# A change to a kernel

A Trainium2 kernel in Tile for eight cores. Each change is traced through the code before it is run; then its result is given, and at the end why.

## The inputs

From the reference program:

~~~python
kernel_name = 'mk_audio_tower_d1_tok_audfeat512_r4_a30714'
~~~

The reference program's inputs, by name, type and shape, before any split over the cores:

~~~text
x: bfloat16 [64, 375, 128]
L0_tok_W: bfloat16 [128, 2048]
L0_tok_b: bfloat16 [128]
L0_attn_w_qkv: bfloat16 [128, 384]
L0_attn_w_out: bfloat16 [128, 128]
L0_attn_b_out: bfloat16 [128]
L0_ffn_w1: bfloat16 [64, 128, 256]
L0_ffn_b1: bfloat16 [64, 256]
L0_ffn_w2: bfloat16 [64, 256, 128]
L0_ffn_b2: bfloat16 [64, 128]
L0_ffn_router_w: bfloat16 [128, 64]
L0_ffn_router_b: bfloat16 [64]
~~~

## The kernel

This version passes the check below.

~~~python
import numpy as np
import ml_dtypes
from concourse import mybir
BF = mybir.dt.bfloat16
F32 = mybir.dt.float32
AF = mybir.ActivationFunctionType
OP = mybir.AluOpType
AX = mybir.AxisListType
NP = 4
NT = 46
TOK = 368
E = 64
H = 256
D = 128
def input_shard_spec():
    return {"x": (("core_a", "core_b", "hbm"), None, None)}
def _consts():
    bf = ml_dtypes.bfloat16
    ident = np.eye(128, dtype=np.float32)
    kmask = np.zeros((128, 8, NT), np.float32)
    for h in range(8):
        kmask[16 * h:16 * h + 16, h, :] = 0.25
    vmask = np.zeros((128, 34), np.float32)
    vmask[0:46, 0:16] = 1.0
    vmask[46:92, 16:32] = 1.0
    vmask[0:46, 32] = 1.0
    vmask[46:92, 33] = 1.0
    sel = np.eye(128, dtype=np.float32)
    sel[127, :] = -1.0
    sel[:, 127] = 0.0
    allc = np.concatenate([ident, sel, kmask.reshape(128, -1), vmask], axis=1)
    return allc.astype(bf)
def kernel(tc, ins, outs):
    nc = tc.nc
    x, out = ins["x"], outs[0]
    ctab = nc.inline_tensor(_consts(), name="ctab")
    NC_ = 256 + 8 * NT + 34
    NEV = 16
    ET = mybir.EngineType
    GT = 184
    CE = 16
    dcomb = [nc.dram_tensor(f"dcomb{g}", [E, GT], BF) for g in range(2)]
    with tc.sbuf_pool(name="big", bufs=1) as big, tc.sbuf_pool(name="wk", bufs=2) as wk, \
            tc.manual_schedule(engines={ET.PE, ET.Activation, ET.DVE, ET.Pool}):
        cst = big.tile([128, NC_], BF, name="cst")
        ident = cst[:, 0:128]
        sel = cst[:, 128:256]
        kmask = cst[:, 256:256 + 8 * NT]
        vmask = cst[:, 256 + 8 * NT:NC_]
        X = big.tile([96, NP, 8, 128], BF, name="X")
        xT = [big.tile([128, 1032], BF, name=f"xT{j}") for j in range(NP)]
        xTv = [t[:, 0:1024].rearrange("d (r s m) -> d r s m", r=8, s=2) for t in xT]
        xf = x[:, :, :].flatten().rearrange("(r d) -> r d", d=128)
        Wsb = big.tile([128, 2048], BF, name="Wsb")
        wqkv = big.tile([128, 384], BF, name="wqkv")
        wout = big.tile([128, 128], BF, name="wout")
        brow = big.tile([1, 2, 128], BF, name="brow")
        rw = big.tile([128, E], BF, name="rw")
        rbrow = big.tile([1, E], BF, name="rbrow")
        rlast = big.tile([1, E], BF, name="rlast")
        b2sb = big.tile([E, D], BF, name="b2sb")
        w1 = big.tile([128, E, H], BF, name="w1")
        w2 = big.tile([128, E, 2, D], BF, name="w2")
        w1d, w2d, b1d = ins["L0_ffn_w1"], ins["L0_ffn_w2"], ins["L0_ffn_b1"]
        def xrows(b, n):
            return xf[375 * b:375 * b + n, :].rearrange("(m r) d -> m (r d)", r=8)
        def load_x1(s, j):
            nc.sync.dma_start(out=X[48 * s:48 * s + 48, j].rearrange("m r d -> m (r d)"), in_=xrows(2 * j + s, 384))
        wz = big.tile([128, 512], BF, name="wz")
        nc.vector.memset(wz[:], 0.0)
        nc.vector.memset(X[64:96, 3, :, :], 0.0)
        nc.scalar.dma_start(out=cst[:, 0:128], in_=ctab[:, 0:128])
        nc.scalar.dma_start(out=Wsb[:, 0:1024], in_=ins["L0_tok_W"][:, 0:1024])
        nc.scalar.dma_start(out=Wsb[:, 1024:2048], in_=ins["L0_tok_W"][:, 1024:2048])
        nc.scalar.dma_start(out=cst[:, 128:NC_], in_=ctab[:, 128:NC_])
        for j in range(3):
            load_x1(0, j)
            load_x1(1, j)
        load_x1(0, 3)
        nc.sync.dma_start(out=X[48:80, 3].rearrange("m r d -> m (r d)"), in_=xrows(7, 256))
        nc.sync.dma_start(out=X[80:94, 3].rearrange("m r d -> m (r d)"),
                          in_=xf[2625 + 256:2625 + 368, :].rearrange("(m r) d -> m (r d)", r=8))
        nc.sync.dma_start(out=X[94:95, 3, 0:7].rearrange("m r d -> m (r d)"),
                          in_=xf[2625 + 368:3000, :].rearrange("(m r) d -> m (r d)", r=7))
        nc.gpsimd.dma_start(out=brow[:, 0], in_=ins["L0_tok_b"][:].unsqueeze(0))
        nc.gpsimd.dma_start(out=brow[:, 1], in_=ins["L0_attn_b_out"][:].unsqueeze(0))
        nc.gpsimd.dma_start(out=rlast[:], in_=ins["L0_ffn_router_w"][127:128, :])
        nc.gpsimd.dma_start(out=rbrow[:], in_=ins["L0_ffn_router_b"][:].unsqueeze(0))
        nc.gpsimd.dma_start(out=wqkv[:], in_=ins["L0_attn_w_qkv"][:, :])
        nc.gpsimd.dma_start(out=rw[:], in_=ins["L0_ffn_router_w"][:, :])
        nc.gpsimd.dma_start(out=wout[:], in_=ins["L0_attn_w_out"][:, :])
        nc.gpsimd.dma_start(out=b2sb[:], in_=ins["L0_ffn_b2"][:, :])
        nc.sync.dma_start(out=w1[127:128, :, :], in_=b1d[:, :].unsqueeze(0))
        lbs = {}
        NS = 6
        def load_w1(k, eng):
            sl = slice(8 * k, 8 * k + 8)
            lb = wk.tile([128, 8, H], BF, name="lb", bufs=4)
            lbs[k] = lb
            if 8 * k < NEV:
                eng.dma_start(out=lb[:], in_=w1d[sl].rearrange("e d h -> d e h"))
            else:
                eng.dma_start(out=w1[0:112, sl], in_=w1d[sl, 0:112, :].rearrange("e d h -> d e h"))
                eng.dma_start(out=w1[112:127, sl], in_=w1d[sl, 112:127, :].rearrange("e d h -> d e h"))
                eng.dma_start(out=lb[:], in_=w1d[sl, 127:128, :].rearrange("e d h -> d e h").to_broadcast([128, 8, H]))
        def load_w2(k, eng):
            sl = slice(8 * k, 8 * k + 8)
            eng.dma_start(out=w2[:, sl], in_=w2d[sl].rearrange("e (p c) d -> p e c d", c=2))
        for k in range(NS):
            load_w1(k, nc.sync)
            if k == 2:
                for q in range(3):
                    load_w2(q, nc.sync)
            elif k > 2:
                load_w2(k, nc.sync)
        nc.scalar.preload_act_table_set("natural_log_exp_and_others")
        ones = big.tile([1, 128], BF, name="ones")
        nc.vector.memset(ones[:], 1.0)
        x2 = [big.tile([128, 2, 128], BF, name=f"x2_{g}") for g in range(2)]
        eps = big.tile([128, 1], F32, name="eps")
        nc.vector.memset(eps[:], 1e-5)
        mhalf = big.tile([128, 2], F32, name="mhalf")
        nc.vector.memset(mhalf[:], -0.5)
        for j in range(NP):
            nc.vector.memset(xT[j][:, 0:1024].rearrange("d (a m) -> d a m", m=64)[:, :, 48:64], 0.0)
            nc.vector.memset(xT[j][:, 1024:1032], 0.0)
        for g in range(2):
            nc.vector.memset(x2[g][:, :, 127:128], 1.0)
        Vbd = [big.tile([92, 2, 2, 4, 34], BF, name=f"Vbd{g}") for g in range(2)]
        rwp = big.tile([128, E], BF, name="rwp")
        x2T = [big.tile([128, 2, 2, NT], BF, name=f"x2T{g}") for g in range(2)]
        hb = [big.tile([128, 2, 128], BF, name=f"hb{g}") for g in range(2)]
        WT = big.tile([128, 16, 128], BF, name="WT")
        combT = [big.tile([E, 2, 2 * NT], BF, name=f"combT{g}") for g in range(2)]
        ysb = [big.tile([128, GT], BF, name=f"ysb{g}") for g in range(2)]
        osb = [big.tile([92, 2 * D], BF, name=f"osb{g}") for g in range(2)]
        every = [big.tile([92, 8, 2 * D], BF, name=f"every{g}") for g in range(2)]
        nsub = [NEV // 4]
        nev = [0]
        def w1_sub(n=1):
            for _ in range(n):
                i = nsub[0]
                if i >= 16:
                    return
                sl = slice(4 * i, 4 * i + 4)
                nc.gpsimd.tensor_tensor(w1[0:127, sl], w1[0:127, sl], lbs[i // 2][0:127, 4 * (i % 2):4 * (i % 2) + 4],
                                        op=OP.subtract)
                nsub[0] += 1
        with tc.psum_pool(name="ph", bufs=1) as ph:
            hpt = [ph.tile([128, 512], F32, name=f"hps{g}") for g in range(2)]
            hps = [hpt[j // 2][:, 128 * (j % 2):128 * (j % 2) + 128] for j in range(NP)]
            y = hpt[0][:].rearrange("p (g t) -> p g t", g=2)[:, :, 0:GT]
            T = [dict(), dict()]
            wt = [None]
            def warm(n, w=128):
                for _ in range(n):
                    nc.tensor.matmul(wt[0][:, 0:w], wz[:, 0:128], wz[:, 0:w], start=True, stop=True,
                                     skip_group_check=True)
            pools = [None, None]
            def ptile(g, shape, dt=F32):
                return pools[g].tile(shape, dt, name="p", tag="p")
            def stats(g, nm):
                mv = wk.tile([128, 2, 2], F32, name=nm + "v", bufs=2)
                st = wk.tile([128, 2, 6], F32, name=nm + "s", bufs=2)
                for a in range(2):
                    nc.vector.bn_stats(st[:, a], hps[2 * g + a])
                for a in range(2):
                    nc.vector.bn_aggr(mv[:, a], st[:, a])
                T[g]["mv"] = mv
            def rstd(g, nm):
                r1 = wk.tile([128, 2], F32, name=nm + "m", bufs=2)
                nc.scalar.activation(r1[:], T[g]["mv"][:, :, 1], AF.Ln, bias=eps[:])
                r2 = wk.tile([128, 2], F32, name=nm + "e", bufs=2)
                nc.scalar.activation(r2[:], r1[:], AF.Exp, scale=-0.5)
                T[g]["rs"] = r2
            def EV(n=1):
                for _ in range(n):
                    i = nev[0]
                    if 2 * i >= NEV:
                        return
                    pe = ptile(1, [128, 512])
                    nc.tensor.matmul(pe[:], sel, lbs[i // 4][:, 2 * (i % 4):2 * (i % 4) + 2].rearrange("p e h -> p (e h)"),
                                     start=True, stop=True)
                    nc.scalar.copy(w1[0:127, 2 * i:2 * i + 2].rearrange("p e h -> p (e h)"), pe[0:127, :])
                    nev[0] += 1
            def rstd_pool(g, nm):
                r1 = wk.tile([128, 2], F32, name=nm + "m", bufs=2)
                nc.gpsimd.tensor_scalar(r1[:], T[g]["mv"][:, :, 1], 1e-5, None, op0=OP.add)
                r2 = wk.tile([128, 2], F32, name=nm + "e", bufs=2)
                nc.gpsimd.tensor_tensor(r2[:], r1[:], mhalf[:], op=OP.pow)
                T[g]["rs"] = r2
            def xpose_w(i):
                pt = ptile(0, [128, 4, 128], BF)
                Wv = Wsb[:].rearrange("e (d p) -> e p d", p=16)
                for q in range(4):
                    nc.tensor.transpose(pt[:, q], Wv[:, 4 * i + q, :], ident[:, :])
                if i % 2 == 1:
                    nc.scalar.copy(WT[:, 4 * i:4 * i + 4], pt[:])
                else:
                    nc.vector.tensor_copy(WT[:, 4 * i:4 * i + 4], pt[:])
            def s_x(j):
                g = j // 2
                pt = ptile(g, [128, 8, 96], BF)
                for r in range(8):
                    nc.tensor.transpose(pt[:, r], X[:, j, r, :], ident[0:96, 0:96])
                pv = pt[:].rearrange("d r (s m) -> d r s m", s=2)
                if j == 0:
                    nc.vector.tensor_copy(xTv[j][:, :, :, 0:48], pv)
                else:
                    nc.scalar.copy(xTv[j][:, :, :, 0:48], pv)
                nc.vector.memset(xTv[j][:, 7, :, 46:47], 0.0)
            def s_patch(g):
                for j in (2 * g, 2 * g + 1):
                    nc.tensor.matmul(hps[j], ones[:], brow[:, 0], start=(j % 2 == 0), stop=False, skip_group_check=True)
                    for p in range(16):
                        o = 128 * (p % 8) + p // 8
                        nc.tensor.matmul(hps[j], xT[j][:, o:o + 128], WT[:, p], start=False, stop=(p == 15),
                                         skip_group_check=True)
            def s_ln1(g):
                stats(g, "a")
            def s_rs1(g):
                rstd(g, "a")
            def s_hn(g):
                hn = wk.tile([128, 2, 128], BF, name="hn", bufs=2)
                for a in range(2):
                    nc.vector.tensor_scalar(hn[:, a], hps[2 * g + a], T[g]["mv"][:, a, 0:1], T[g]["rs"][:, a:a + 1],
                                            op0=OP.subtract, op1=OP.mult)
                T[g]["hn"] = hn
            def s_hnT(g):
                pt = ptile(g, [128, 2, 128], BF)
                for a in range(2):
                    nc.tensor.transpose(pt[:, a], T[g]["hn"][:, a], ident[:, :])
                hnT = wk.tile([128, 4, 64], BF, name="hnT", bufs=2)
                nc.scalar.copy(hnT[:].rearrange("p s n -> p (s n)"), pt[:].rearrange("p a n -> p (a n)"))
                T[g]["hnT"] = hnT
            def s_qk(g):
                hf = T[g]["hnT"][:].rearrange("p s n -> p (s n)")
                pq = ptile(g, [128, 2, 256])
                nc.tensor.matmul(pq[:, 1], wqkv[:, 128:256], hf, start=True, stop=True)
                nc.tensor.matmul(pq[:, 0], wqkv[:, 0:128], hf, start=True, stop=True)
                kT = wk.tile([128, 4, 64], BF, name="kT", bufs=2)
                nc.scalar.copy(kT[:].rearrange("p s n -> p (s n)"), pq[:, 1])
                qT = wk.tile([128, 4, 64], BF, name="qT", bufs=2)
                nc.scalar.copy(qT[:].rearrange("p s n -> p (s n)"), pq[:, 0])
                hnd = wk.tile([128, 4, 2, NT], BF, name="hnd", bufs=2)
                nc.vector.tensor_copy(hnd[:], T[g]["hnT"][:, :, 0:NT].unsqueeze(2).to_broadcast([128, 4, 2, NT]))
                T[g].update(kT=kT, qT=qT, hnd=hnd)
            def s_kbd(g, a):
                if a == 0:
                    T[g]["Kbd"] = [None, None]
                Kbd = wk.tile([128, 2, 8, NT], BF, name="Kbd", bufs=4)
                nc.vector.tensor_tensor(
                    Kbd[:],
                    T[g]["kT"][:, 2 * a:2 * a + 2, 0:NT].unsqueeze(2).to_broadcast([128, 2, 8, NT]),
                    kmask.rearrange("p (h k) -> p h k", h=8).unsqueeze(1).to_broadcast([128, 2, 8, NT]), op=OP.mult)
                T[g]["Kbd"][a] = Kbd
            def s_S(g, a):
                ps = ptile(g, [128, 8, NT])
                for s in range(2):
                    nc.tensor.matmul(ps[64 * s:64 * s + 64].rearrange("p h k -> p (h k)"),
                                     T[g]["qT"][:, 2 * a + s], T[g]["Kbd"][a][:, s].rearrange("p h k -> p (h k)"),
                                     start=True, stop=True)
                T[g]["ps", a] = ps
            def s_mx(g, a):
                mx = wk.tile([128, 8], F32, name="mx", bufs=4)
                nc.vector.tensor_reduce(mx[:], T[g]["ps", a][:], op=OP.max, axis=AX.X)
                T[g]["mx", a] = mx
            def s_sub(g, a):
                sx = wk.tile([128, 8, NT], F32, name="sx", bufs=4)
                nc.vector.tensor_tensor(sx[:], T[g]["ps", a][:], T[g]["mx", a][:].unsqueeze(2).to_broadcast([128, 8, NT]),
                                        op=OP.subtract)
                T[g]["sx", a] = sx
            def s_V(g):
                pv = ptile(g, [92, 4, 128])
                for s in range(4):
                    nc.tensor.matmul(pv[:, s], T[g]["hnd"][:, s].rearrange("p a n -> p (a n)"), wqkv[:, 256:384],
                                     start=True, stop=True, skip_group_check=True)
                T[g]["pv"] = pv
            def s_Vm(g):
                pv = T[g]["pv"]
                nc.vector.tensor_tensor(
                    Vbd[g][:, :, :, :, 0:32].rearrange("p a s g c -> p (a s g) c"),
                    pv[:].rearrange("p s (g c) -> p (s g) c", c=32),
                    vmask[0:92, 0:32].unsqueeze(1).to_broadcast([92, 16, 32]), op=OP.mult)
            def s_exp(g, a):
                P = wk.tile([128, 8 * NT], BF, name="P", bufs=4)
                nc.scalar.activation(P[:], T[g]["sx", a][:].rearrange("p h k -> p (h k)"), AF.Exp)
                T[g]["P", a] = P
            def s_PT(g, a, eng):
                if a == 0:
                    T[g]["PT"] = wk.tile([92, 2, 4, 128], BF, name="PT", bufs=2)
                pp = ptile(g, [92, 4, 128], BF)
                for q in range(4):
                    nc.tensor.transpose(pp[:, q], T[g]["P", a][:, 92 * q:92 * q + 92], ident[:, :])
                if eng == "a":
                    nc.scalar.copy(T[g]["PT"][:, a], pp[:])
                else:
                    nc.vector.tensor_copy(T[g]["PT"][:, a], pp[:])
            def s_PV(g):
                po = ptile(g, [128, 2, 4, 34])
                for a in range(2):
                    for s in range(2):
                        for q in range(4):
                            nc.tensor.matmul(po[64 * s:64 * s + 64, a, q], T[g]["PT"][:, a, q, 64 * s:64 * s + 64],
                                             Vbd[g][:, a, s, q], start=True, stop=True, skip_group_check=True)
                ri = wk.tile([128, 8, 2], F32, name="ri", bufs=2)
                pog = po[:].rearrange("p a q c -> p (a q) c")
                nc.vector.reciprocal(ri[:], pog[:, :, 32:34])
                on = wk.tile([128, 2, 128], BF, name="on", bufs=2)
                nc.vector.tensor_tensor(
                    on[:].rearrange("p a (q b c) -> p (a q) b c", q=4, b=2),
                    pog[:, :, 0:32].rearrange("p g (b c) -> p g b c", b=2),
                    ri[:].unsqueeze(3).to_broadcast([128, 8, 2, 16]), op=OP.mult)
                T[g]["on"] = on
            def s_oT(g):
                pt = ptile(g, [128, 2, 128], BF)
                for a in range(2):
                    nc.tensor.transpose(pt[:, a], T[g]["on"][:, a], ident[:, :])
                oT = wk.tile([128, 2, 128], BF, name="oT", bufs=2)
                nc.scalar.copy(oT[:], pt[:])
                T[g]["oT"] = oT
            def s_bo(g):
                for a in range(2):
                    nc.tensor.matmul(hps[2 * g + a], ones[:], brow[:, 1], start=False, stop=False, skip_group_check=True)
            def s_out(g):
                for a in range(2):
                    nc.tensor.matmul(hps[2 * g + a], T[g]["oT"][:, a], wout[:], start=False, stop=True,
                                     skip_group_check=True)
            def s_ln2(g):
                stats(g, "b")
            def s_rs2(g):
                rstd(g, "b")
            def s_x2(g):
                for a in range(2):
                    nc.vector.tensor_scalar(x2[g][:, a, 0:127], hps[2 * g + a][:, 0:127], T[g]["mv"][:, a, 0:1],
                                            T[g]["rs"][:, a:a + 1], op0=OP.subtract, op1=OP.mult)
            def s_x2T(g):
                pt = ptile(g, [128, 2, 2, 64], BF)
                for a in range(2):
                    nc.tensor.transpose(pt[:, a].rearrange("p s n -> p (s n)"), x2[g][:, a], ident[:, :])
                nc.vector.tensor_copy(x2T[g][:], pt[:, :, :, 0:NT])
                nc.scalar.copy(hb[g][:], hpt[g][:, 0:256].rearrange("p (a d) -> p a d", a=2))
            def s_logit(g):
                pl = ptile(g, [92, 2, E])
                for a in range(2):
                    nc.tensor.matmul(pl[:, a], x2T[g][:, a].rearrange("p s n -> p (s n)"), rwp[:], start=True, stop=True,
                                     skip_group_check=True)
                nm = wk.tile([92, 2], F32, name="nm", bufs=2)
                nc.vector.tensor_reduce(nm[:], pl[:], op=OP.max, axis=AX.X, negate=True)
                nl = wk.tile([92, 2, E], F32, name="nl", bufs=2)
                nc.vector.tensor_scalar(nl[:], pl[:], -1.0, None, op0=OP.mult)
                T[g].update(nl=nl, pl=pl, nm=nm)
            def s_e1(g):
                e1 = wk.tile([92, 2, E], F32, name="e1", bufs=2)
                sm = wk.tile([92, 2], F32, name="sm", bufs=2)
                for a in range(2):
                    nc.scalar.activation(e1[:, a], T[g]["pl"][:, a], AF.Exp, bias=T[g]["nm"][:, a:a + 1],
                                         accum_out=sm[:, a:a + 1])
                T[g].update(e1=e1, sm=sm)
            def s_th1(g):
                nh = wk.tile([92, 2], F32, name="nh", bufs=1)
                nc.vector.tensor_scalar(nh[:], T[g]["nm"][:], 0.5, None, op0=OP.mult)
                th = wk.tile([92, 2, E], F32, name="th", bufs=2)
                for a in range(2):
                    nc.scalar.activation(th[:, a], T[g]["pl"][:, a], AF.Tanh, bias=nh[:, a:a + 1], scale=0.5)
                T[g]["th"] = th
            def s_th2(g, nm):
                th = T[g]["th"]
                nc.vector.tensor_scalar(th[:], th[:], -1.0, 1.0, op0=OP.mult, op1=OP.add)
                re = wk.tile([92, 2, E], F32, name="re", bufs=2)
                nc.vector.reciprocal(re[:], th[:])
                ex = wk.tile([92, 2, E], F32, name=nm, bufs=2)
                nc.vector.tensor_scalar(ex[:], re[:], 2.0, -1.0, op0=OP.mult, op1=OP.add)
                T[g][nm] = ex
            def s_th3(g):
                sm = wk.tile([92, 2], F32, name="sm", bufs=2)
                nc.vector.tensor_reduce(sm[:], T[g]["e1"][:], op=OP.add, axis=AX.X)
                r1 = wk.tile([92, 2], F32, name="r1", bufs=2)
                nc.vector.reciprocal(r1[:], sm[:])
                nc.vector.tensor_scalar(r1[:], r1[:], 0.5, None, op0=OP.mult)
                r2 = wk.tile([92, 2], F32, name="r2", bufs=2)
                nc.vector.tensor_scalar(r2[:], r1[:], -1.0, None, op0=OP.mult)
                th = wk.tile([92, 2, E], F32, name="th", bufs=2)
                for a in range(2):
                    nc.scalar.activation(th[:, a], T[g]["e1"][:, a], AF.Tanh, scale=r1[:, a:a + 1], bias=r2[:, a:a + 1])
                T[g]["th"] = th
            def s_top(g, rnd):
                nl = T[g]["nl"]
                m8 = wk.tile([92, 2, 8], F32, name="m8", bufs=4)
                for a in range(2):
                    nc.vector.max(m8[:, a], nl[:, a])
                if rnd == 2:
                    nc.vector.memset(m8[:, :, 6:8], 3.0e38)
                for a in range(2):
                    nc.vector.match_replace(nl[:, a], m8[:, a], nl[:, a], -3.0e38)
            def s_top0(g):
                s_top(g, 0)
            def s_z(g):
                r1 = wk.tile([92, 2], F32, name="r1", bufs=2)
                nc.vector.reciprocal(r1[:], T[g]["sm"][:])
                r2 = wk.tile([92, 2], F32, name="r2", bufs=2)
                nc.vector.tensor_scalar(r2[:], r1[:], -1.0, None, op0=OP.mult)
                z = wk.tile([92, 2, E], F32, name="z", bufs=2)
                for a in range(2):
                    nc.scalar.activation(z[:, a], T[g]["e1"][:, a], AF.Exp, scale=r1[:, a:a + 1], bias=r2[:, a:a + 1])
                T[g]["z"] = z
            def s_top1(g):
                s_top(g, 1)
            def s_top2(g):
                s_top(g, 2)
            def s_comb(g):
                cw = wk.tile([92, 2, E], F32, name="cw", bufs=2)
                cs = wk.tile([92, 2], F32, name="cs", bufs=2)
                for a in range(2):
                    nc.vector.scalar_tensor_tensor(cw[:, a], T[g]["nl"][:, a], -1.0e38, T[g]["z"][:, a], op0=OP.is_gt,
                                                   op1=OP.mult, accum_out=cs[:, a:a + 1])
                rc = wk.tile([92, 2], F32, name="rc", bufs=2)
                nc.vector.reciprocal(rc[:], cs[:])
                cmb = wk.tile([92, 2, E], BF, name="cmb", bufs=2)
                nc.vector.tensor_tensor(cmb[:], cw[:], rc[:].unsqueeze(2).to_broadcast([92, 2, E]), op=OP.mult)
                T[g]["cmb"] = cmb
            def s_combT(g):
                pc = ptile(1, [E, 2, 92], BF)
                for a in range(2):
                    nc.tensor.transpose(pc[:, a], T[g]["cmb"][:, a], ident[0:92, 0:92])
                nc.vector.tensor_copy(combT[g][:], pc[:])
                nc.gpsimd.dma_start(out=dcomb[g][:, :], in_=combT[g][:].rearrange("e a t -> e (a t)"))
            cbs = {}
            def s_cb(g, k):
                cb = wk.tile([128, CE, GT], BF, name="cb", bufs=5)
                nc.gpsimd.dma_start(out=cb[:], in_=dcomb[g][CE * k:CE * k + CE, :].unsqueeze(0).to_broadcast([128, CE, GT]))
                cbs[(g, k)] = cb
            def s_y0(g):
                yg = y[:, g]
                nc.tensor.matmul(yg, b2sb[:], combT[g][:].rearrange("e a t -> e (a t)"), start=(g == 0), stop=False,
                                 skip_group_check=True)
                iv = ident.rearrange("p (s n) -> p s n", s=2)[:, :, 0:NT]
                for a in range(2):
                    nc.tensor.matmul(y[:, g, 92 * a:92 * a + 92], hb[g][:, a], iv, start=False, stop=False,
                                     skip_group_check=True)
            stages = [s_patch, s_ln1, s_rs1, s_hn, s_hnT, s_qk, s_kbd, s_S, s_V, s_exp, s_PT, s_PV, s_oT, s_out,
                      s_ln2, s_rs2, s_x2, s_x2T, s_logit, s_top0, s_z, s_top1, s_top2, s_comb]
            with tc.psum_pool(name="pB", bufs=2) as pB:
                pools[1] = pB
                with tc.psum_pool(name="pA", bufs=3) as pA, tc.psum_pool(name="pW", bufs=1) as pW:
                    wt[0] = pW.tile([128, 512], F32, name="wt")
                    pools[0] = pA
                    warm(5, 512)
                    s_x(0)
                    warm(2, 512)
                    s_x(1)
                    warm(2, 512)
                    xpose_w(0)
                    xpose_w(1)
                    xpose_w(2)
                    xpose_w(3)
                    nc.vector.tensor_copy(
                        Vbd[0][:, :, :, :, 32:34].rearrange("p a s g c -> p (a s g) c"),
                        vmask[0:92, 32:34].unsqueeze(1).to_broadcast([92, 16, 2]))
                    nc.vector.tensor_copy(
                        Vbd[1][:, :, :, :, 32:34].rearrange("p a s g c -> p (a s g) c"),
                        vmask[0:92, 32:34].unsqueeze(1).to_broadcast([92, 16, 2]))
                    pr = ptile(0, [128, E])
                    nc.tensor.matmul(pr[:], ones[:], rlast[:], start=True, stop=True)
                    nc.vector.tensor_tensor(rwp[:], rw[:], pr[:], op=OP.subtract)
                    nc.gpsimd.dma_start(out=rwp[127:128, :], in_=rbrow[:])
                    s_x(2)
                    s_x(3)
                    s_patch(0)
                    s_patch(1)
                    s_ln1(0)
                    s_rs1(0)
                    s_hn(0)
                    s_ln1(1)
                    s_hnT(0)
                    warm(2)
                    s_qk(0)
                    s_rs1(1)
                    s_hn(1)
                    s_bo(0)
                    EV(1)
                    s_kbd(0, 0)
                    s_kbd(0, 1)
                    s_S(0, 0)
                    s_hnT(1)
                    s_mx(0, 0)
                    s_S(0, 1)
                    s_sub(0, 0)
                    s_mx(0, 1)
                    EV(1)
                    s_V(0)
                    s_exp(0, 0)
                    s_sub(0, 1)
                    s_PT(0, 0, "v")
                    s_exp(0, 1)
                    s_Vm(0)
                    EV(1)
                    s_PT(0, 1, "v")
                    warm(3)
                    s_qk(1)
                    s_PV(0)
                    s_kbd(1, 0)
                    w1_sub(4)
                    s_bo(1)
                    s_oT(0)
                    EV(1)
                    s_kbd(1, 1)
                    s_out(0)
                    s_S(1, 0)
                    s_ln2(0)
                    s_rs2(0)
                    s_mx(1, 0)
                    EV(1)
                    warm(4)
                    s_x2(0)
                    s_S(1, 1)
                    s_x2T(0)
                    s_sub(1, 0)
                    s_logit(0)
                    warm(3)
                    s_e1(0)
                    s_mx(1, 1)
                    s_top0(0)
                    s_z(0)
                    EV(1)
                    s_sub(1, 1)
                    s_exp(1, 0)
                    s_top1(0)
                    EV(1)
                    s_top2(0)
                    s_exp(1, 1)
                    s_comb(0)
                    EV(1)
                    w1_sub(2)
                with tc.psum_pool(name="pf", bufs=2) as pf:
                    Bst = [lambda: (s_V(1), s_Vm(1)), lambda: s_PT(1, 0, "a"), lambda: s_PT(1, 1, "v"), lambda: s_PV(1), lambda: s_oT(1),
                           lambda: s_out(1), lambda: (s_ln2(1), rstd_pool(1, "b")), lambda: s_x2(1), lambda: s_x2T(1),
                           lambda: s_logit(1), lambda: (s_th1(1), s_top0(1)), lambda: s_th2(1, "e1"), lambda: s_th3(1),
                           lambda: s_top1(1), lambda: s_th2(1, "z"), lambda: s_top2(1), lambda: s_comb(1), lambda: s_combT(1)]
                    items = [(g, i) for g in range(2) for i in range(E // 2)]
                    NI = len(items)
                    NPE = 8
                    G = {}
                    G2 = {}
                    CP = {}
                    mp = [0]
                    qp = [0]
                    def mult(n):
                        g, i = items[n]
                        if n < NPE:
                            cbe = CP.pop(n)[:]
                        else:
                            cb = cbs[(g, 2 * i // CE)]
                            o = 2 * i % CE
                            cbe = cb[:, o:o + 2].rearrange("p e t -> p (e t)")
                        g2 = wk.tile([128, 2, 2 * GT], BF, name="g2", bufs=4)
                        nc.vector.tensor_tensor(g2[:], G.pop(n)[:], cbe.unsqueeze(1).to_broadcast([128, 2, 2 * GT]), op=OP.mult)
                        G2[n] = g2
                    def cpm(n):
                        g, i = items[n]
                        cp = ptile(1, [128, 2 * GT])
                        for q in range(2):
                            nc.tensor.matmul(cp[:, GT * q:GT * q + GT], ident[0:E, 2 * i + q:2 * i + q + 1].to_broadcast([E, 128]),
                                             combT[g][:].rearrange("e a t -> e (a t)"), start=True, stop=True,
                                             skip_group_check=True)
                        CP[n] = cp
                    def mm1(n):
                        g, i = items[n]
                        hh = pf.tile([128, 2, 512], F32, name="hh")
                        for q in range(2):
                            for c in range(2):
                                nc.tensor.matmul(hh[:, c, GT * q:GT * q + GT],
                                                 w1[:, 2 * i + q, :].rearrange("d (p c) -> d c p", c=2)[:, c],
                                                 x2T[g][:].rearrange("p a s n -> p (a s n)"), start=True, stop=True,
                                                 skip_group_check=True)
                        gt = wk.tile([128, 2, 2 * GT], BF, name="g", bufs=9)
                        nc.scalar.activation(gt[:], hh[:, :, 0:2 * GT], AF.Gelu)
                        G[n] = gt
                    def mm2(n):
                        g, i = items[n]
                        g2 = G2.pop(n)
                        if i == 0:
                            s_y0(g)
                        for q in range(2):
                            for c in range(2):
                                nc.tensor.matmul(y[:, g], w2[:, 2 * i + q, c], g2[:, c, GT * q:GT * q + GT], start=False,
                                                 stop=(i == E // 2 - 1 and q == 1 and c == 1), skip_group_check=True)
                    def fin1(g):
                        nc.scalar.copy(ysb[g][:], y[:, g])
                    def fin2(g):
                        po = ptile(1, [92, 2, D], BF)
                        for k in range(2):
                            nc.tensor.transpose(po[:, k], ysb[g][:].rearrange("d (i k) -> d k i", k=2)[:, k], ident[:, :])
                        nc.vector.tensor_copy(osb[g][:], po[:].rearrange("p k d -> p (k d)"))
                    def lag(n):
                        return 6 if n < 8 else (5 if n < 12 else (4 if n < 16 else (3 if n < 20 else 2)))
                    for n in range(NI + 8):
                        if n >= 2 and n % 4 != 3 and Bst:
                            Bst.pop(0)()
                        if n < NI:
                            mm1(n)
                        L = lag(n)
                        while mp[0] <= min(n - L, NI - 1):
                            m = mp[0]
                            if m < NPE:
                                cpm(m)
                            mult(m)
                            mp[0] += 1
                        while qp[0] <= min(n - L - 1, NI - 1):
                            mm2(qp[0])
                            if qp[0] == 31:
                                fin1(0)
                            if qp[0] == 33:
                                fin2(0)
                            qp[0] += 1
                        if n == 1:
                            s_combT(0)
                            s_cb(0, 1)
                            s_cb(0, 2)
                            load_w1(6, nc.gpsimd)
                            load_w2(6, nc.gpsimd)
                            s_cb(0, 3)
                            load_w1(7, nc.gpsimd)
                            load_w2(7, nc.gpsimd)
                        elif n == 3:
                            w1_sub(2)
                        elif 9 < n < 30 and n % 2 == 0:
                            w1_sub(1)
                        if n > 0 and not Bst and (1, 0) not in cbs:
                            for k in range(4):
                                s_cb(1, k)
                        if mp[0] == NI and qp[0] == NI:
                            break
                    fin1(1)
                    fin2(1)
        ov = out[:, :, :].flatten().rearrange("(r g i f) -> g i r f", r=8, g=2, f=2 * D) if len(out.shape) == 3 else \
            out[:, :].flatten().rearrange("(r g i f) -> g i r f", r=8, g=2, f=2 * D)
        with tc.collective(replica_groups=[list(range(8))], shared_outs=[every[0][:], every[1][:]], sems=2) as cc:
            for g in range(2):
                sem = cc.sems[g]
                inc = cc.remote_dma_broadcast_einops(every[g][:], osb[g][:], remote_sem=sem, repeat="R p f -> S p R f")
                cc.wait_inc(sem, inc, acquire=[every[g][:]])
        for g in range(2):
            nc.sync.dma_start(out=ov[g], in_=every[g][:])
~~~

## The check

Each version is built for the chip and then run in the instruction-level simulator with its race detector on. The run must end, and the outputs must be finite and agree with the reference within bounds. A version can fail by a data race, a semaphore race, a deadlock, NaN or inf, wrong values, a read of memory that it has not written, or a refusal by the build. The simulator fills memory that was never written with NaN and refuses most reads of bytes that still belong to an earlier tile. Tile gives a tile its slot at its first write; tiles of one tag take their slots in the order in which the code first writes them, while other ready work may be reordered; a deadlock over slots is found when the kernel is built.

## Change 1, to the kernel above

~~~diff
--- before.py
+++ after.py
@@ -209,8 +209,8 @@
                 else:
                     nc.scalar.copy(xTv[j][:, :, :, 0:48], pv)
                 nc.vector.memset(xTv[j][:, 7, :, 46:47], 0.0)
-            def s_patch(g):
-                for j in (2 * g, 2 * g + 1):
+            def s_patch(j):
+                if True:
                     nc.tensor.matmul(hps[j], ones[:], brow[:, 0], start=(j % 2 == 0), stop=False, skip_group_check=True)
                     for p in range(16):
                         o = 128 * (p % 8) + p // 8
@@ -220,11 +220,18 @@
                 stats(g, "a")
             def s_rs1(g):
                 rstd(g, "a")
+            def s_nb(g):
+                nb = wk.tile([128, 1], F32, name="nb", bufs=4)
+                nc.vector.scalar_tensor_tensor(nb[:], T[g]["mv"][:, 1, 0:1], -1.0, T[g]["rs"][:, 1:2], op0=OP.mult, op1=OP.mult)
+                T[g]["nb"] = nb
+            def norm(g, out0, out1, w):
+                s_nb(g)
+                nc.vector.tensor_scalar(out0, hps[2 * g][:, 0:w], T[g]["mv"][:, 0, 0:1], T[g]["rs"][:, 0:1],
+                                        op0=OP.subtract, op1=OP.mult)
+                nc.scalar.activation(out1, hps[2 * g + 1][:, 0:w], AF.Identity, scale=T[g]["rs"][:, 1:2], bias=T[g]["nb"][:])
             def s_hn(g):
                 hn = wk.tile([128, 2, 128], BF, name="hn", bufs=2)
-                for a in range(2):
-                    nc.vector.tensor_scalar(hn[:, a], hps[2 * g + a], T[g]["mv"][:, a, 0:1], T[g]["rs"][:, a:a + 1],
-                                            op0=OP.subtract, op1=OP.mult)
+                norm(g, hn[:, 0], hn[:, 1], 128)
                 T[g]["hn"] = hn
             def s_hnT(g):
                 pt = ptile(g, [128, 2, 128], BF)
@@ -331,9 +338,7 @@
             def s_rs2(g):
                 rstd(g, "b")
             def s_x2(g):
-                for a in range(2):
-                    nc.vector.tensor_scalar(x2[g][:, a, 0:127], hps[2 * g + a][:, 0:127], T[g]["mv"][:, a, 0:1],
-                                            T[g]["rs"][:, a:a + 1], op0=OP.subtract, op1=OP.mult)
+                norm(g, x2[g][:, 0, 0:127], x2[g][:, 1, 0:127], 127)
             def s_x2T(g):
                 pt = ptile(g, [128, 2, 2, 64], BF)
                 for a in range(2):
@@ -424,12 +429,13 @@
                 for a in range(2):
                     nc.tensor.transpose(pc[:, a], T[g]["cmb"][:, a], ident[0:92, 0:92])
                 nc.vector.tensor_copy(combT[g][:], pc[:])
-                nc.gpsimd.dma_start(out=dcomb[g][:, :], in_=combT[g][:].rearrange("e a t -> e (a t)"))
+                nc.sync.dma_start(out=dcomb[g][:, :], in_=combT[g][:].rearrange("e a t -> e (a t)"))
             cbs = {}
-            def s_cb(g, k):
+            def s_cb(g, lo, hi):
                 cb = wk.tile([128, CE, GT], BF, name="cb", bufs=5)
-                nc.gpsimd.dma_start(out=cb[:], in_=dcomb[g][CE * k:CE * k + CE, :].unsqueeze(0).to_broadcast([128, CE, GT]))
-                cbs[(g, k)] = cb
+                nc.sync.dma_start(out=cb[:, 0:hi - lo], in_=dcomb[g][lo:hi, :].unsqueeze(0).to_broadcast([128, hi - lo, GT]))
+                for e in range(lo, hi):
+                    cbs[(g, e)] = (cb, e - lo)
             def s_y0(g):
                 yg = y[:, g]
                 nc.tensor.matmul(yg, b2sb[:], combT[g][:].rearrange("e a t -> e (a t)"), start=(g == 0), stop=False,
@@ -468,70 +474,71 @@
                     s_x(3)
                     s_patch(0)
                     s_patch(1)
+                    s_patch(2)
                     s_ln1(0)
                     s_rs1(0)
                     s_hn(0)
-                    s_ln1(1)
+                    EV(1)
                     s_hnT(0)
                     warm(2)
                     s_qk(0)
-                    s_rs1(1)
-                    s_hn(1)
+                    EV(2)
+                    s_patch(3)
                     s_bo(0)
-                    EV(1)
                     s_kbd(0, 0)
                     s_kbd(0, 1)
                     s_S(0, 0)
-                    s_hnT(1)
+                    s_S(0, 1)
                     s_mx(0, 0)
-                    s_S(0, 1)
                     s_sub(0, 0)
-                    s_mx(0, 1)
                     EV(1)
                     s_V(0)
                     s_exp(0, 0)
+                    s_mx(0, 1)
                     s_sub(0, 1)
                     s_PT(0, 0, "v")
                     s_exp(0, 1)
                     s_Vm(0)
-                    EV(1)
                     s_PT(0, 1, "v")
                     warm(3)
+                    s_ln1(1)
+                    s_rs1(1)
+                    s_PV(0)
+                    s_hn(1)
+                    s_hnT(1)
+                    s_oT(0)
                     s_qk(1)
-                    s_PV(0)
+                    s_out(0)
                     s_kbd(1, 0)
+                    EV(1)
                     w1_sub(4)
                     s_bo(1)
-                    s_oT(0)
+                    s_ln2(0)
+                    s_S(1, 0)
+                    s_rs2(0)
                     EV(1)
                     s_kbd(1, 1)
-                    s_out(0)
-                    s_S(1, 0)
-                    s_ln2(0)
-                    s_rs2(0)
-                    s_mx(1, 0)
-                    EV(1)
                     warm(4)
                     s_x2(0)
+                    s_x2T(0)
+                    s_mx(1, 0)
                     s_S(1, 1)
-                    s_x2T(0)
-                    s_sub(1, 0)
                     s_logit(0)
                     warm(3)
                     s_e1(0)
-                    s_mx(1, 1)
+                    s_sub(1, 0)
                     s_top0(0)
                     s_z(0)
+                    s_mx(1, 1)
+                    s_exp(1, 0)
+                    s_sub(1, 1)
+                    s_top1(0)
+                    s_exp(1, 1)
+                    s_top2(0)
                     EV(1)
-                    s_sub(1, 1)
-                    s_exp(1, 0)
-                    s_top1(0)
-                    EV(1)
-                    s_top2(0)
-                    s_exp(1, 1)
                     s_comb(0)
                     EV(1)
-                    w1_sub(2)
+                    w1_sub(4)
                 with tc.psum_pool(name="pf", bufs=2) as pf:
                     Bst = [lambda: (s_V(1), s_Vm(1)), lambda: s_PT(1, 0, "a"), lambda: s_PT(1, 1, "v"), lambda: s_PV(1), lambda: s_oT(1),
                            lambda: s_out(1), lambda: (s_ln2(1), rstd_pool(1, "b")), lambda: s_x2(1), lambda: s_x2T(1),
@@ -539,7 +546,7 @@
                            lambda: s_top1(1), lambda: s_th2(1, "z"), lambda: s_top2(1), lambda: s_comb(1), lambda: s_combT(1)]
                     items = [(g, i) for g in range(2) for i in range(E // 2)]
                     NI = len(items)
-                    NPE = 8
+                    NPE = 6
                     G = {}
                     G2 = {}
                     CP = {}
@@ -550,8 +557,7 @@
                         if n < NPE:
                             cbe = CP.pop(n)[:]
                         else:
-                            cb = cbs[(g, 2 * i // CE)]
-                            o = 2 * i % CE
+                            cb, o = cbs[(g, 2 * i)]
                             cbe = cb[:, o:o + 2].rearrange("p e t -> p (e t)")
                         g2 = wk.tile([128, 2, 2 * GT], BF, name="g2", bufs=4)
                         nc.vector.tensor_tensor(g2[:], G.pop(n)[:], cbe.unsqueeze(1).to_broadcast([128, 2, 2 * GT]), op=OP.mult)
@@ -615,20 +621,19 @@
                             qp[0] += 1
                         if n == 1:
                             s_combT(0)
-                            s_cb(0, 1)
-                            s_cb(0, 2)
-                            load_w1(6, nc.gpsimd)
-                            load_w2(6, nc.gpsimd)
-                            s_cb(0, 3)
-                            load_w1(7, nc.gpsimd)
-                            load_w2(7, nc.gpsimd)
-                        elif n == 3:
-                            w1_sub(2)
-                        elif 9 < n < 30 and n % 2 == 0:
+                            s_cb(0, 2 * NPE, 16)
+                            s_cb(0, 16, 32)
+                            load_w1(6, nc.sync)
+                            load_w2(6, nc.sync)
+                            s_cb(0, 32, 48)
+                            load_w1(7, nc.sync)
+                            load_w2(7, nc.sync)
+                            s_cb(0, 48, 64)
+                        elif 12 < n < 30 and n % 2 == 0:
                             w1_sub(1)
-                        if n > 0 and not Bst and (1, 0) not in cbs:
+                        if n > 1 and not Bst and (1, 0) not in cbs:
                             for k in range(4):
-                                s_cb(1, k)
+                                s_cb(1, CE * k, CE * k + CE)
                         if mp[0] == NI and qp[0] == NI:
                             break
                     fin1(1)
~~~

### Trace

1. Diff inventory, in order.
- `s_patch(j)` handles one 128-column half of bank `hpt[j // 2]`.
- `s_nb` and `norm` are new: tag `nb` (fp32 [128,1], bufs=4). Half 0 is normalised on DVE, half 1 by an ACT `Identity` with pointer scale and bias.
- `s_hn` and `s_x2` use `norm` with widths 128 and 127.
- The `dcomb` store and the `cb` loads move from Pool to SP. `cbs` is now keyed by expert, value `(cb, e - lo)`.
- The prologue is reordered: `EV`, `s_patch(2/3)`, group 1 attention, `w1_sub`.
- `NPE` goes from 8 to 6, and `mult` uses the new lookup.
- At n == 1 there are four `s_cb` calls and loads 6 and 7 on SP. `w1_sub(1)` runs from n=14.

2. Split patch: does bank `hpt[1]` lose a partial sum? `start=(j % 2 == 0)` is true for j=2, which clears the bank's bits and writes columns 0–127. j=3 starts with `start=False` on columns 128–255, whose bits are clear, so its first matmul overwrites and the next 16 add; the Trainium skill's PSUM page states that rule. Between `s_patch(2)` and `s_patch(3)` PE writes `hnT`, `qk` and `EV` tiles, all in pA, pB or pW. Nothing else touches `hpt[1]`.
`s_ln1(1)` stands after `s_patch(3)`, so both halves exist when read. `s_bo(1)` stands after `s_hn(1)`, so hn sees the value before the output bias; `s_bo(0)` likewise follows `s_hn(0)`.

3. Arithmetic of `norm`. `nb = (mean * -1.0) * rs`; ACT gives `rs*x + nb = (x - mean)*rs`, equal to the DVE form. `mv[:, 1, 0:1]` and `rs[:, 1:2]` belong to half 1, and half 0 uses index 0. In all four uses `T[g]["mv"]` and `T[g]["rs"]` are fresh: ln1/rs1 before hn, ln2/rs2 before x2(0), ln2 with `rstd_pool` before x2(1) (n=10, then n=12).
Operands: PSUM fp32 input, SBUF [128,1] fp32 scale and bias, bf16 SBUF output. All are legal on ACT. `Identity` sits in every table set as filler, so no set is missing it.

4. Do the DVE read of `hps[2g]` and the ACT read of `hps[2g+1]` collide, being in the same bank and all quadrants? They are slices of one tile `hpt[g]`, and same-bank accesses by two engines within a tensor are serialised by the dependency tracker. The same tracker orders `s_bo` after both readers. Question closed by `hps = [hpt[j // 2][:, ...]`.
For x2, column 127 is not written by `norm`; the early `memset(x2[g][:, :, 127:128], 1.0)` supplies it.

5. `EV` count: 1 (after hn(0)) + 2 + 1 + 1 + 1 + 1 + 1 = 8, so i=0..7 and experts 0–15 are all done before the loop. `lb` has 4 slots: loads 4 and 5 each need one freed; `lbs[0]` is freed after EV 0–3, `lbs[1]` after EV 4–7. The last EV precedes the second `w1_sub(4)`, which covers i=8..11 and reads `lbs[4]` and `lbs[5]`. The first covers i=4..7, freeing `lbs[2]` and `lbs[3]` for later loads. No cycle: each release stands earlier in program order.
In the loop i=12,13,14,15 come at n=14,16,18,20, after loads 6 and 7 of n=1. `mm1` first needs experts 48, 52, 56, 60 at n=24, 26, 28, 30. The subtraction is therefore written before each read, and tracked.

6. PSUM slots, pB (2). s_x(2), s_x(3), EV, hnT(1), qk(1) and EV each release in their own stage. S(1,0) then holds one slot; the EV after `s_rs2(0)` takes the other and its ACT copy frees it; S(1,1) takes it. No `ptile(1)` lies between S(1,1) and `s_sub(1,0)`. Both subs come before the EV after `s_top2(0)`. Two is enough.
pA (3): hnT(0) slot 0, qk(0) 1, S(0,0) 2, S(0,1) 0, V(0) 1 (qk's copies are earlier). PT(0,0) takes 2, freed by `s_sub(0,0)`; PT(0,1) takes 0, freed by `s_sub(0,1)`; by PV(0)'s first write the slots of PT(0,0) and V(0) are both free. Never four live.

7. Loop, `cpm` with NPE=6. m=0 at n=6, m=1 at n=7, m=2,3 at n=8 (lag 5), m=4 at n=9, m=5 at n=10. Each `cp` is read by the `mult` beside it. The logit(1) tile is taken at n=14, after these. `combT[0]` is written at n=1, before cpm(0).

8. Lookup: m=6 (n=11) reads `cbs[(0, 12)]` = (tile A, 0), m=7 reads offset 2. A is written for `0:4`, so nothing unwritten is read. m=8 reads (B, 0), m=15 (B, 14), m=16 (C, 0), m=31 (D, 14). Group 1: m=32 reads key (1, 0), m=63 (1, 62) offset 14. Every even key is present, and pairs never straddle tiles since all bounds are even.

9. `cb` slots: 5. Group 0 takes four, (1,0..15) the fifth. The next three wait for A (m=6,7), B (m=8–15), C (m=16–23). `Bst` has 18 entries, popped at n=2,4,5,6,8,...,24,25, so the group 1 loads are issued at n=25, after `s_combT(1)` in that trip. By then mult has reached m=23, so every awaited release is earlier on DVE. The guard `(1, 0) not in cbs` becomes false once expert 0 is stored.

10. SP moves: can a `cb` load read `dcomb` before the store lands? The skill's DMA page says same-queue DMAs are not ordered, so a completion wait is needed. SP is also outside the manual-schedule engines, so printed order alone does not fix its order. Store and load name the same `dcomb[g]` tensor, and read-after-write dependencies and all semaphores are generated from access history; how raw DRAM tensors enter that history is not printed. No manual wait was removed with the engine change.
HWDGE legality: plain copies, no cast or accumulate, at most 128 partitions, few descriptors; a zero-step source is allowed. SP does not stall on a later event: the loads at n=1 wait for combT(0), the `dcomb` store and earlier releases.

11. Space. `big` is about 110,800 bytes per partition. `wk`: lb 16,384, cb 29,440, g2 5,888, g 13,248, hn/hnT/kT/qT 4,096, hnd 1,472, Kbd 5,888, mx 128, sx 5,888, P 2,944, PT 2,048, on/oT/ri 2,176, the six [2,E] fp32 tags 6,144, cmb and m8 768, small statistics about 1,060, nb 128 when padded: about 97,700. The total is near 208,500 against about 212,800 bytes, so `nb` fits. PSUM stays at 2+2+3+1 = 8 banks, then 2+2+4 = 8.

12. Weighing. No certain fault appears: slots, keys, bits and arithmetic all close. The riskiest new access is the SP `cb` read of `dcomb`, closed by the tracked dependency between `out=dcomb[g][:, :]` and `in_=dcomb[g][lo:hi, :]`. Next is the paired ACT/DVE read of one bank, closed by both being slices of `hpt[g]`. The forecast is a pass, with a remaining doubt of a DRAM race.

Verdict before the run: it passes the check (chance of passing: 84 in 100).

### Result

The version passed the check.

## Why change 1 passed

A near version deadlocked:

~~~text
concourse.bass_interp.DeadlockException: Deadlock detected!
Tile p_554 (needed by I-555, InstMatmult from kernel.py::182) is waiting for a slot of tag 'p' (without tag= or offset=, a tile's tag is its name) of pool 'pB' (bufs=2); all of that tag's slots are held by p_534, p_551.
If the tiles on a line above must be live at the same time, raise bufs= for their tag or give some of them another tag.
Core 0, ins I-556, InstTensorCopy from kernel.py::184 deadlocked waiting for instruction I-555, InstMatmult from kernel.py::182 to complete in instruction I-556
[cut]
~~~

From that version to this one:

~~~diff
--- before.py
+++ after.py
@@ -517,11 +517,11 @@
                     s_S(1, 0)
                     s_rs2(0)
+                    EV(1)
                     s_kbd(1, 1)
                     warm(4)
                     s_x2(0)
-                    s_S(1, 1)
-                    EV(1)
                     s_x2T(0)
                     s_mx(1, 0)
+                    s_S(1, 1)
                     s_logit(0)
                     warm(3)
~~~

The tightest place is tag `p` of pool `pB`, with `bufs=2`. `s_S(1, 0)` takes one slot and keeps it until `s_sub(1, 0)` has read the scores. In this version `EV(1)` stands right after `s_rs2(0)`, while only that slot is held. Its `nc.scalar.copy` frees the second slot, and `s_S(1, 1)` then takes it. The next `pB` tile is the `EV(1)` after `s_top2(0)`, behind both subtractions.

In the near version `s_S(1, 1)` stood before `EV(1)`. The message has p_554, first written by a matmul, waiting for a slot while p_534 and p_551 hold both. The hunk header `-209,8` of change 1 places lines 182 and 184 at EV's matmul and its ACT copy, so p_554 is EV's `pe`. Counting tiles and instructions back in code order gives p_551 for `s_S(1, 1)` and p_534 for `s_S(1, 0)`.

The manual schedule keeps each engine that it lists, PE, ACT, DVE and Pool, in code order. PE stops at EV's matmul, so the `s_x2T(0)` transposes behind it never run. The DVE copy in `s_x2T(0)` then waits, and `s_mx(1, 0)` and `s_sub(1, 0)` sit behind it on DVE. The slot's release thus depends on the stopped matmul.

The rule comes from code and message: a tile's first write needs a free slot whose release does not lie behind that write. The build found the cycle, so no program reached a chip.

The trace in hindsight. The forecast was right. Step 6 decided it: it walks `pB` and puts the EV tile between S(1,0) and S(1,1), with no third tile before the subtractions.

Step 11 is false at "PT 2,048": `[92, 2, 4, 128]` in BF is 2,048 bytes per buffer and `bufs=2` gives 4,096. Hence "about 97,700" should be 99,744. With each tile padded to 32 bytes `big` is 110,976, so "near 208,500" should be 210,720. That still fits in about 212,800, with about 2,100 bytes spare.

Step 5 is false at "each release stands earlier in program order" for loads 4 and 5: the loop `for k in range(NS)` writes them before any `EV`, so the releases they wait for stand later in the code. There is still no cycle, because no `EV`, nor any work before the last one, reads what loads 4 and 5 bring.

Step 10 rested on an unprinted point, how DRAM tensors enter the dependency history. The pass settles that door for the simulator only: its race detector found nothing in the `dcomb` store and loads. Step 12 ranked that risk first; the near version's failure shows the slot order was the sharper one.

To carry over. When stages are reordered under a manual schedule, list for each pool tag the tiles live at every new allocation, and check that the reader that frees a slot is not queued, through any engine, behind the write that waits for it.
